# A change to a kernel

A Trainium2 kernel in Tile for eight cores. Each change is traced through the code before it is run; then its result is given, and at the end why.

## The inputs

From the reference program:

~~~python
kernel_name = 'mk_xattn_ffn_d1_seqx_r8_de2672'
~~~

The reference program's inputs, by name, type and shape, before any split over the cores:

~~~text
x: bfloat16 [32, 64, 256]
ctx_1024: bfloat16 [32, 64, 128]
fside_BxSx2_0: bfloat16 [32, 64, 2]
L0_xattn_Wq: bfloat16 [256, 256]
L0_xattn_Wkv: bfloat16 [128, 512]
L0_xattn_Wout: bfloat16 [256, 256]
L0_xattn_bout: bfloat16 [256]
L0_ffn_gamma: bfloat16 [256]
L0_ffn_beta: bfloat16 [256]
L0_ffn_mu: bfloat16 [256, 16, 128]
L0_ffn_scale: bfloat16 [1]
L0_ffn_W1: bfloat16 [16, 256, 64]
L0_ffn_b1: bfloat16 [16, 64]
L0_ffn_W2: bfloat16 [16, 64, 256]
L0_ffn_b2: bfloat16 [16, 256]
~~~

## The kernel

This version passes the check below.

~~~python
import math
from contextlib import ExitStack
import concourse.bass as bass
from concourse import mybir
from concourse.masks import make_identity
FP = mybir.dt.float32
BF = mybir.dt.bfloat16
ACT = mybir.ActivationFunctionType
ALU = mybir.AluOpType
AX = mybir.AxisListType
CORES = ("core_a", "core_b", "hbm")
SCALE = 1.0 / math.sqrt(8.0)
MAGIC = 1.5 * 2.0**23
def input_shard_spec():
    return {
        "x": (CORES, None, None),
        "ctx_1024": (CORES, None, None),
        "fside_BxSx2_0": (CORES, None, None),
    }
def kernel(tc, ins, outs):
    nc = tc.nc
    out = outs[0][:, :, :]
    ins = {n: h[(slice(None),) * len(h.shape)] for n, h in ins.items()}
    with ExitStack() as es:
        es.enter_context(nc.allow_low_precision(reason="bf16 operands"))
        es.enter_context(nc.allow_non_contiguous_dma(reason="small vectors"))
        sb = es.enter_context(tc.sbuf_pool(name="sb", bufs=1))
        ps = es.enter_context(tc.psum_pool(name="ps", bufs=1))
        def T(shape, dt, name):
            return sb.tile(shape, dt, name=name)
        def PA(shape, dt=FP, name="pa"):
            return ps.tile(shape, dt, name=name, tag="a", bufs=4)
        def PB(shape, dt=FP, name="pb"):
            return ps.tile(shape, dt, name=name, tag="b", bufs=2)
        every = T([128, 2, 8, 256], BF, "every")
        osb = T([128, 2, 256], BF, "osb")
        ccx = es.enter_context(
            tc.collective(replica_groups=[list(range(8))], shared_outs=[every[:]], sems=2)
        )
        es.enter_context(tc.manual_schedule())
        def load(name, shape, src):
            tl = T(shape, BF, name)
            nc.sync.dma_start(out=tl[:], in_=src)
            return tl
        x = load("x", [128, 2, 256], ins["x"].flatten().rearrange("(t p d) -> p t d", p=128, d=256))
        posr = load("posr", [128, 2, 2], ins["fside_BxSx2_0"].flatten().rearrange("(t q p) -> q t p", t=2, p=2))
        ctx = load("ctx", [128, 2, 128], ins["ctx_1024"].flatten().rearrange("(t p d) -> p t d", p=128, d=128))
        wkv = load("wkv", [128, 512], ins["L0_xattn_Wkv"])
        wq = load("wq", [128, 2, 256], ins["L0_xattn_Wq"].rearrange("(k p) n -> p k n", p=128))
        muv = ins["L0_ffn_mu"].rearrange("(k p) e s -> p k (e s)", p=128)
        mu = [load(f"mu{c}", [128, 2, 1024], muv[:, :, 1024 * c:1024 * c + 1024]) for c in range(2)]
        wo = T([128, 2, 256], BF, "wo")
        wov = ins["L0_xattn_Wout"].rearrange("(pr hp d) n -> hp pr d n", hp=2, d=8)
        for hp in range(2):
            nc.sync.dma_start(out=wo[:, hp, :], in_=wov[hp])
        bout = load("bout", [1, 256], ins["L0_xattn_bout"].unsqueeze(0))
        scl = load("scl", [128, 1], ins["L0_ffn_scale"].unsqueeze(0).to_broadcast([128, 1]))
        gam = load("gam", [128, 2], ins["L0_ffn_gamma"].rearrange("(k p) -> p k", p=128))
        bet = load("bet", [128, 2], ins["L0_ffn_beta"].rearrange("(k p) -> p k", p=128))
        b1 = load("b1", [1, 1024], ins["L0_ffn_b1"].flatten().unsqueeze(0))
        w1v = ins["L0_ffn_W1"].rearrange("e (k p) h -> k p e h", p=128)
        w1 = [load(f"w1{k}", [128, 16, 64], w1v[k]) for k in range(2)]
        b2 = load("b2", [16, 256], ins["L0_ffn_b2"])
        w2 = load("w2", [128, 8, 256], ins["L0_ffn_W2"].rearrange("(pr two) h d -> (two h) pr d", two=2))
        nc.scalar.preload_act_table_set("trig_and_small")
        ident = T([128, 128], BF, "ident")
        make_identity(nc, ident[:])
        ones = T([128, 512], BF, "ones")
        nc.vector.memset(ones[:], 1.0)
        eps = T([128, 3], FP, "eps")
        nc.vector.memset(eps[:, 2:3], -0.5)
        nc.vector.memset(eps[:, 0:1], 1e-30)
        nc.vector.memset(eps[:, 1:2], 10.0 * math.log(2.0))
        fcon = T([128, 2, 2, 2], FP, "fcon")
        for h in range(2):
            f = (1.0, 0.01)[h] / (2.0 * math.pi)
            nc.vector.memset(fcon[:, 1, h, 0:1], -f)
            nc.vector.memset(fcon[:, 1, h, 1:2], f)
            nc.vector.memset(fcon[:, 0, h, :], f)
        fil = PA([128, 512], name="fil")
        for _ in range(7):
            nc.tensor.matmul(fil[:], lhsT=ones[:, 0:128], rhs=ones[:], start=True, stop=True)
        vbf = T([128, 1152], BF, "vb")
        nc.vector.memset(vbf[:].bitcast(FP), 0.0)
        vb = vbf[:].rearrange("p (t h b d) -> p t h b d", t=2, h=32, b=2)
        for b in range(2):
            nc.vector.memset(vb[64 * b:64 * b + 64, :, :, b, 8], 1.0)
        mask = T([128, 4], FP, "mask")
        nc.vector.tensor_reduce(
            out=mask[:], in_=ident[:].rearrange("p (g h d) -> p h g d", g=4, h=4, d=8), axis=AX.XY, op=ALU.add
        )
        mask4 = T([128, 4, 64], BF, "mask4")
        nc.vector.tensor_copy(mask4[:], mask[:].unsqueeze(2).to_broadcast([128, 4, 64]))
        ysb = T([128, 2, 16, 65], BF, "ysb")
        nc.gpsimd.memset(ysb[:, :, :, 64], 1.0)
        st = T([128, 2, 6], FP, "st")
        mv = T([128, 2, 2], FP, "mv")
        rs = T([128, 2], FP, "rs")
        u = T([128, 2, 4, 4], FP, "u")
        kk = T([128, 2, 4, 4], FP, "kk")
        def norm1(t):
            nc.vector.bn_stats(st[:, t], x[:, t])
            nc.vector.bn_aggr(mv[:, t], st[:, t])
            nc.vector.tensor_scalar(rs[:, t:t + 1], mv[:, t, 1:2], 1e-5, None, op0=ALU.add)
            nc.gpsimd.tensor_tensor(rs[:, t:t + 1], rs[:, t:t + 1], eps[:, 2:3], op=ALU.pow)
        norm1(0)
        nc.vector.tensor_tensor(
            u[:], posr[:].rearrange("q t p -> q (t p)").unsqueeze(1).unsqueeze(3).to_broadcast([128, 2, 4, 4]),
            fcon[:].rearrange("q c h m -> q c (h m)").unsqueeze(2).to_broadcast([128, 2, 4, 4]), op=ALU.mult,
        )
        nc.vector.tensor_scalar(u[:, 0], u[:, 0], 0.25, None, op0=ALU.add)
        nc.vector.tensor_scalar(kk[:], u[:], MAGIC, MAGIC, op0=ALU.add, op1=ALU.subtract)
        nc.vector.tensor_tensor(u[:], u[:], kk[:], op=ALU.subtract)
        norm1(1)
        th = T([128, 2, 2, 16, 8], BF, "th")
        for t in range(2):
            nc.scalar.activation(
                th[:, t],
                u[:, :, 2 * t:2 * t + 2].rearrange("q c p j -> q c (p j)").unsqueeze(2).to_broadcast([128, 2, 16, 8]),
                ACT.Sin, scale=2.0 * math.pi,
            )
        nc.scalar.preload_act_table_set("natural_log_exp_and_others")
        wks = T([128, 256], BF, "wks")
        wv = wkv[:, 0:256].rearrange("p (n m) -> p n m", m=2)
        nc.gpsimd.tensor_copy(wks[:].rearrange("p (n m) -> p n m", m=2), wv[:, :, ::-1])
        wqs = T([128, 2, 256], BF, "wqs")
        wv = wq[:].rearrange("p k (n m) -> p k n m", m=2)
        nc.gpsimd.tensor_copy(wqs[:].rearrange("p k (n m) -> p k n m", m=2), wv[:, :, :, ::-1])
        ctp = PA([128, 256], BF, name="ctp")
        for t in range(2):
            nc.tensor.transpose(ctp[:, 128 * t:128 * t + 128], ctx[:, t], ident[:])
        ctT = T([128, 256], BF, "ctT")
        nc.vector.tensor_copy(ctT[:], ctp[:])
        xn = T([128, 2, 256], BF, "xn")
        xtp = PB([128, 2, 2, 128], BF, name="xtp")
        xnT = T([128, 2, 2, 128], BF, "xnT")
        tabp = PB([128, 2, 2, 128], BF, name="tabp")
        tab = T([128, 2, 2, 128], BF, "tab")
        def norm_x(t):
            nc.vector.tensor_scalar(xn[:, t], x[:, t], mv[:, t, 0:1], rs[:, t:t + 1], op0=ALU.subtract, op1=ALU.mult)
        def table(t, eng):
            for c in range(2):
                nc.tensor.transpose(tabp[:, t, c], th[:, t, c].rearrange("p r d -> p (r d)"), ident[:])
            eng(tab[:, t], tabp[:, t])
        def flip_x(t, eng):
            for k in range(2):
                nc.tensor.transpose(xtp[:, t, k], xn[:, t, 128 * k:128 * k + 128], ident[:])
            eng(xnT[:, t], xtp[:, t])
        def k_proj(t):
            kp = PA([128, 2, 2, 128], name="kp")
            for c in range(2):
                for hf in range(2):
                    nc.tensor.matmul(
                        kp[:, c, hf], lhsT=(wkv, wks)[c][:, 128 * hf:128 * hf + 128],
                        rhs=ctT[:, 128 * t:128 * t + 128], start=True, stop=True,
                    )
            return kp
        def q_proj(t):
            qp = PA([128, 2, 2, 128], name="qp")
            for c in range(2):
                for hf in range(2):
                    for k in range(2):
                        nc.tensor.matmul(
                            qp[:, c, hf], lhsT=(wq, wqs)[c][:, k, 128 * hf:128 * hf + 128], rhs=xnT[:, t, k],
                            start=k == 0, stop=k == 1,
                        )
            return qp
        def rope(raw, t, name):
            ab = T([128, 2, 2, 128], BF, f"{name}ab{t}")
            r = T([128, 2, 128], BF, f"{name}r{t}")
            if t:
                rb = T([128, 2, 2, 128], BF, f"{name}raw{t}")
                nc.scalar.copy(rb[:], raw[:])
                raw = rb
            nc.vector.tensor_tensor(
                ab[:], raw[:], tab[:, t].unsqueeze(2).to_broadcast([128, 2, 2, 128]), op=ALU.mult
            )
            nc.vector.tensor_tensor(r[:], ab[:, 0], ab[:, 1], op=ALU.add)
            return r
        def spread(t):
            qbd = T([128, 4, 4, 64], BF, f"qbd{t}")
            nc.vector.tensor_tensor(
                qbd[:], qrs[t][:].rearrange("p f (b q) -> p (f b) q", b=2).unsqueeze(2).to_broadcast([128, 4, 4, 64]),
                mask4[:].unsqueeze(1).to_broadcast([128, 4, 4, 64]), op=ALU.mult,
            )
            return qbd
        rzs, krs, qrs, qbds = [None] * 2, [None] * 2, [None] * 2, [None] * 2
        norm_x(0)
        table(0, nc.vector.tensor_copy)
        kp0 = k_proj(0)
        flip_x(0, nc.vector.tensor_copy)
        norm_x(1)
        krs[0] = rope(kp0, 0, "k")
        table(1, nc.scalar.copy)
        qp0 = q_proj(0)
        flip_x(1, nc.scalar.copy)
        kp1 = k_proj(1)
        qp1 = q_proj(1)
        vp = PB([128, 2, 256], name="vp")
        for t in range(2):
            nc.tensor.matmul(vp[:, t], lhsT=ctT[:, 128 * t:128 * t + 128], rhs=wkv[:, 256:512], start=True, stop=True)
        qrs[0] = rope(qp0, 0, "q")
        qbds[0] = spread(0)
        krs[1] = rope(kp1, 1, "k")
        qrs[1] = rope(qp1, 1, "q")
        for b in range(2):
            sl = slice(64 * b, 64 * b + 64)
            nc.scalar.copy(
                vb[sl, :, :, b, 0:8].rearrange("p t h d -> p (t h) d"),
                vp[sl].rearrange("p t (h d) -> p (t h) d", d=8),
            )
        qbds[1] = spread(1)
        sclf = T([128, 1], FP, "sclf")
        nc.gpsimd.tensor_copy(sclf[:], scl[:])
        gb = T([128, 2, 2], FP, "gb")
        nc.gpsimd.tensor_scalar(gb[:, 0], gam[:], (1.0 + 1e-5) ** -0.5, 0.0, op0=ALU.mult, op1=ALU.add)
        nc.gpsimd.tensor_copy(gb[:, 1], bet[:])
        x1 = T([128, 2, 256], FP, "x1")
        xh = T([128, 2, 256], BF, "xh")
        lnT = T([128, 2, 2, 128], BF, "lnT")
        nT = T([128, 2, 2, 128], BF, "nT")
        st2 = T([128, 2, 6], FP, "st2")
        mv2 = T([128, 2, 2], FP, "mv2")
        rs2 = T([128, 2], FP, "rs2")
        pts = [T([128, 4, 2, 4, 64], BF, f"pt{t}") for t in range(2)]
        rzs = [T([128, 16, 2], FP, f"rz{t}") for t in range(2)]
        ats = [T([128, 2, 16, 8], BF, f"at{t}") for t in range(2)]
        atTs = [T([128, 2, 2, 64], BF, f"atT{t}") for t in range(2)]
        sqs = [T([128, 2, 128], BF, f"sq{t}") for t in range(2)]
        rns = [T([128, 128], FP, f"rn{t}") for t in range(2)]
        rnbs = [T([128, 128], BF, f"rnb{t}") for t in range(2)]
        def score(t, g):
            s = PA([128, 2, 256], name="s")
            gs = slice(32 * g, 32 * g + 32)
            for hf in range(2):
                for bb in range(2):
                    nc.tensor.matmul(
                        s[64 * bb:64 * bb + 64, hf], lhsT=krs[t][gs, hf, 64 * bb:64 * bb + 64],
                        rhs=qbds[t][gs, 2 * hf + bb].rearrange("p h q -> p (h q)"), start=True, stop=True,
                    )
            nc.scalar.activation(pts[t][:, g].rearrange("p f h q -> p f (h q)"), s[:], ACT.Exp, scale=SCALE)
        def residual(t):
            big = PB([128, 1024], name="avop")
            nc.tensor.matmul(big[:, 512:768], lhsT=ones[0:1, 0:128], rhs=bout[:], start=True, stop=False)
            nc.tensor.matmul(big[:, 512:768], lhsT=ident[:], rhs=x[:, t], start=False, stop=False)
            return big
        def weigh(t, g, big):
            av = big[:, 0:288].rearrange("p (r c) -> p r c", c=18)
            for pr in (2 * g, 2 * g + 1, 2 * g + 8, 2 * g + 9):
                for hp in range(2):
                    nc.tensor.matmul(
                        av[64 * hp:64 * hp + 64, pr],
                        lhsT=pts[t][:, g, pr // 8, 2 * (pr % 2) + hp],
                        rhs=vb[:, t, 2 * pr + hp].rearrange("p b d -> p (b d)"),
                        start=True, stop=True,
                    )
        def middle(t, big):
            av = big[:, 0:288].rearrange("p (r b d) -> p r b d", b=2, d=9)
            atp = big[:, 320:448].bitcast(BF).rearrange("p (b h q) -> p b h q", b=2, h=2)
            op = big[:, 512:768]
            nc.vector.reciprocal(rzs[t][:], av[:, :, :, 8])
            nc.vector.tensor_tensor(
                ats[t][:].rearrange("p b r d -> p r b d"), av[:, :, :, 0:8],
                rzs[t][:].unsqueeze(3).to_broadcast([128, 16, 2, 8]), op=ALU.mult,
            )
            for bb in range(2):
                nc.tensor.transpose(
                    atp[:, bb].rearrange("p h q -> p (h q)"), ats[t][:, bb].rearrange("p r d -> p (r d)"), ident[:]
                )
            yield
            nc.vector.tensor_copy(atTs[t][:].rearrange("p h b q -> p b h q"), atp)
            for hp in range(2):
                nc.tensor.matmul(
                    op, lhsT=atTs[t][:, hp].rearrange("p b q -> p (b q)"), rhs=wo[:, hp], start=False, stop=hp == 1
                )
            yield
            nc.vector.bn_stats(st2[:, t], op)
            nc.vector.bn_aggr(mv2[:, t], st2[:, t])
            nc.vector.tensor_scalar(rs2[:, t:t + 1], mv2[:, t, 1:2], 1e-10 / (1.0 + 1e-5), None, op0=ALU.add)
            nc.gpsimd.tensor_tensor(rs2[:, t:t + 1], rs2[:, t:t + 1], eps[:, 2:3], op=ALU.pow)
            yield
            nc.vector.tensor_scalar(xh[:, t], op, mv2[:, t, 0:1], rs2[:, t:t + 1], op0=ALU.subtract, op1=ALU.mult)
            nc.scalar.copy(x1[:, t], op)
            tp = PA([128, 2, 128], BF, name="tp")
            for k in range(2):
                nc.tensor.transpose(tp[:, k], xh[:, t, 128 * k:128 * k + 128], ident[:])
            yield
            nc.scalar.activation(lnT[:, t, 0], tp[:, 0], ACT.Identity, scale=gb[:, 0, 0:1], bias=gb[:, 1, 0:1])
            nc.vector.tensor_scalar(lnT[:, t, 1], tp[:, 1], gb[:, 0, 1:2], gb[:, 1, 1:2], op0=ALU.mult, op1=ALU.add)
            nc.vector.tensor_tensor(sqs[t][:], lnT[:, t], lnT[:, t], op=ALU.mult)
            ss = PA([128, 128], name="ss")
            for k in range(2):
                nc.tensor.matmul(ss[:], lhsT=ones[:, 0:128], rhs=sqs[t][:, k], start=k == 0, stop=k == 1)
            nc.scalar.activation(rns[t][:], ss[:], ACT.Ln, scale=2.0**20, bias=eps[:, 0:1])
            nc.scalar.activation(rnbs[t][:], rns[t][:], ACT.Exp, scale=-0.5, bias=eps[:, 1:2])
            yield
            nc.vector.scalar_tensor_tensor(
                nT[:, t], rnbs[t][:].unsqueeze(1).to_broadcast([128, 2, 128]), 1e12, lnT[:, t],
                op0=ALU.min, op1=ALU.mult,
            )
            yield
        def expert_in(t):
            yp = PB([128, 16, 64], name="yp")
            for c in range(2):
                o = yp[:, 8 * c:8 * c + 8].rearrange("p e h -> p (e h)")
                nc.tensor.matmul(o, lhsT=ones[0:1, 0:128], rhs=b1[:, 512 * c:512 * c + 512], start=True, stop=False)
                for k in range(2):
                    nc.tensor.matmul(
                        o, lhsT=lnT[:, t, k], rhs=w1[k][:, 8 * c:8 * c + 8].rearrange("p e h -> p (e h)"),
                        start=False, stop=k == 1,
                    )
            nc.scalar.copy(ysb[:, t, :, 0:64], yp[:])
        musq = [T([128, 2, 1024], BF, f"musq{c}") for c in range(2)]
        mun = T([128, 2, 2048], BF, "mun")
        rmus = [T([128, 8], FP, f"rmu{c}") for c in range(2)]
        rmubs = [T([128, 8], BF, f"rmub{c}") for c in range(2)]
        for c in range(2):
            nc.gpsimd.tensor_tensor(musq[c][:], mu[c][:], mu[c][:], op=ALU.mult)
        def mu_norms(c):
            mss = PA([128, 8], name="mss")
            for j in range(8):
                for k in range(2):
                    nc.tensor.matmul(
                        mss[:, j:j + 1], lhsT=musq[c][:, k, 128 * j:128 * j + 128], rhs=ones[:, 0:1],
                        start=k == 0, stop=k == 1,
                    )
            nc.scalar.activation(rmus[c][:], mss[:], ACT.Ln, scale=2.0**20, bias=eps[:, 0:1])
            nc.scalar.activation(rmus[c][:], rmus[c][:], ACT.Exp, scale=-0.5, bias=eps[:, 1:2])
            nc.vector.tensor_scalar(rmubs[c][:], rmus[c][:], 1e12, sclf[:], op0=ALU.min, op1=ALU.mult)
        def mu_scale(c):
            rb = PA([128, 8, 128], BF, name="rb")
            for j in range(8):
                nc.tensor.transpose(rb[:, j], rmubs[c][:, j:j + 1].to_broadcast([128, 128]), ident[:])
            for k in range(2):
                nc.vector.tensor_tensor(
                    mun[:, k, 1024 * c:1024 * c + 1024], mu[c][:, k], rb[:].rearrange("p a b -> p (a b)"), op=ALU.mult
                )
        cc = T([128, 2, 16, 128], BF, "cc")
        dd = T([128, 2, 16, 128], BF, "dd")
        hn = T([128, 2, 16, 2, 64], BF, "hn")
        hh = T([128, 2, 16, 2, 64], BF, "hh")
        HG = ((0, 6), (6, 12), (12, 16))
        rzh = [[T([128, 2, e1 - e0], FP, f"rzh{t}{e0}") for e0, e1 in HG] for t in range(2)]
        dzb = [T([128, 16], BF, f"dzb{t}") for t in range(2)]
        rcs = [T([128, 2], FP, f"rc{t}") for t in range(2)]
        zTs = [T([16, 128], BF, f"zT{t}") for t in range(2)]
        def logits(t, c):
            lp = PA([128, 4, 128], name="lp")
            for j in range(4):
                e = 4 * c + j
                for k in range(2):
                    nc.tensor.matmul(
                        lp[:, j], lhsT=mun[:, k, 128 * e:128 * e + 128], rhs=nT[:, t, k], start=k == 0, stop=k == 1
                    )
            return lp
        def soft(t, c):
            nc.scalar.activation(cc[:, t, 4 * c:4 * c + 4], logits(t, c)[:], ACT.Exp)
        def flip(t, c):
            dp = PA([128, 8, 128], BF, name="dp")
            for j in range(8):
                nc.tensor.transpose(dp[:, j], cc[:, t, 8 * c + j], ident[:])
            nc.vector.tensor_copy(dd[:, t, 8 * c:8 * c + 8], dp[:])
        def hidden(t, g):
            e0, e1 = HG[g]
            n = e1 - e0
            hp = PB([128, 2, 512], name="hp")
            hv = hp[:, :, 0:65 * n].rearrange("p b (e h) -> p b e h", e=n)
            for e in range(e0, e1):
                for bb in range(2):
                    bs = slice(64 * bb, 64 * bb + 64)
                    nc.tensor.matmul(hv[:, bb, e - e0], lhsT=dd[bs, t, e], rhs=ysb[bs, t, e], start=True, stop=True)
            rz = rzh[t][g]
            nc.vector.reciprocal(rz[:], hv[:, :, :, 64])
            nc.vector.tensor_tensor(
                hn[:, t, e0:e1].rearrange("p e b h -> p b e h"), hv[:, :, :, 0:64],
                rz[:].unsqueeze(3).to_broadcast([128, 2, n, 64]), op=ALU.mult,
            )
        def zsum(t):
            zp = PA([128, 16], name="zp")
            for e in range(16):
                nc.tensor.matmul(zp[:, e:e + 1], lhsT=cc[:, t, e], rhs=ones[:, 0:1], start=True, stop=True)
            nc.vector.tensor_copy(dzb[t][:], zp[:])
            nc.vector.tensor_reduce(out=rcs[t][:, 0:1], in_=zp[:], axis=AX.X, op=ALU.add)
            nc.vector.reciprocal(rcs[t][:, 1:2], rcs[t][:, 0:1])
            ztp = PA([16, 128], BF, name="ztp")
            nc.tensor.transpose(ztp[:], dzb[t][:], ident[:])
            nc.vector.tensor_copy(zTs[t][:], ztp[:])
        def gelu(t, g):
            sl = slice(*HG[g])
            nc.scalar.activation(hh[:, t, sl], hn[:, t, sl], ACT.Gelu)
        def mix(t):
            gp = PB([128, 8, 128], name="gp")
            gs = T([128, 8, 128], BF, f"gs{t}")
            fp = PA([128, 256], name="fp")
            nc.tensor.matmul(fp[:], lhsT=zTs[t][:], rhs=b2[:], start=True, stop=False)
            def expand(e0, e1):
                for e in range(e0, e1):
                    for bb in range(2):
                        o = 64 * (e % 2)
                        nc.tensor.matmul(
                            gp[o:o + 64, e // 2, 64 * bb:64 * bb + 64], lhsT=hh[:, t, e, bb],
                            rhs=cc[:, t, e, 64 * bb:64 * bb + 64], start=True, stop=True,
                        )
            def fold(r0, r1):
                for r in range(r0, r1):
                    nc.tensor.matmul(fp[:], lhsT=gs[:, r], rhs=w2[:, r], start=False, stop=r == 7)
            expand(0, 8)
            nc.vector.tensor_copy(gs[:, 0:4], gp[:, 0:4])
            expand(8, 16)
            nc.vector.tensor_copy(gs[:, 4:8], gp[:, 4:8])
            fold(0, 4)
            fold(4, 8)
            nc.vector.scalar_tensor_tensor(osb[:, t], fp[:], rcs[t][:, 1:2], x1[:, t], op0=ALU.mult, op1=ALU.add)
        def send(t):
            inc = ccx.remote_dma_broadcast_einops(
                every[:, t], osb[:, t], remote_sem=ccx.sems[t], repeat="R p f -> S p R f"
            )
            ccx.wait_inc(ccx.sems[t], inc, acquire=[every[:, t]])
            nc.sync.dma_start(
                out=out.flatten().rearrange("(r t p d) -> t p r d", t=2, p=128, d=256)[t], in_=every[:, t]
            )
        ok = T([128, 65], BF, "ok")
        clip = T([128, 2, 32], FP, "clip")
        clis = T([128, 1], FP, "clis")
        cnt = T([1, 1], FP, "cnt")
        bad = T([1, 1], mybir.dt.int32, "bad")
        def guard(t):
            r = rzs[t][:].rearrange("p a b -> p (a b)")
            nc.gpsimd.tensor_scalar(clip[:, t], r, 1e-30, 1e25, op0=ALU.max, op1=ALU.min)
            nc.vector.tensor_tensor(ok[:, 32 * t:32 * t + 32], clip[:, t], r, op=ALU.is_equal)
        def verdict():
            okp = PA([1, 65], name="okp")
            nc.tensor.matmul(okp[:], lhsT=ones[:, 0:1], rhs=ok[:], start=True, stop=True)
            nc.vector.tensor_reduce(out=cnt[:], in_=okp[:], axis=AX.X, op=ALU.add)
            nc.vector.tensor_scalar(bad[:], cnt[:], 128.0 * 65 - 0.5, None, op0=ALU.is_lt)
        pb = T([128, 4, 2, 64], BF, "pb")
        pd = T([128, 4, 2, 64], FP, "pd")
        pm = T([128, 4, 2], FP, "pm")
        cm = T([128, 6], FP, "cm")
        cs = T([128, 4, 512], BF, "cs")
        def slow_score(t, g):
            gs = slice(32 * g, 32 * g + 32)
            s = PA([128, 4, 2, 64], name="ws")
            for j in range(4):
                hf, h2 = j // 2, j % 2
                for bb in range(2):
                    nc.tensor.matmul(
                        s[:, j, bb], lhsT=qbds[t][gs, 2 * hf + bb, 2 * h2:2 * h2 + 2].rearrange("p h q -> p (h q)"),
                        rhs=krs[t][gs, hf, 64 * bb:64 * bb + 64], start=True, stop=True,
                    )
            nc.vector.tensor_reduce(out=pm[:], in_=s[:], axis=AX.X, op=ALU.max)
            nc.vector.tensor_tensor(
                pd[:], s[:], pm[:].unsqueeze(3).to_broadcast([128, 4, 2, 64]), op=ALU.subtract
            )
            nc.scalar.activation(pb[:], pd[:], ACT.Exp, scale=SCALE)
            wp = PA([128, 4, 128], BF, name="wp")
            for j in range(4):
                nc.tensor.transpose(wp[:, j], pb[:, j].rearrange("p b k -> p (b k)"), ident[:])
            nc.vector.tensor_copy(pts[t][:, g].rearrange("p f (a h) q -> p (f a) (h q)", a=2), wp[:])
        def slow_soft(t, c):
            lp = logits(t, c)
            lv = lp[:].rearrange("p e (b q) -> p e b q", b=2)
            nc.vector.tensor_reduce(out=pm[:], in_=lv, axis=AX.X, op=ALU.max)
            nc.vector.tensor_tensor(pd[:], lv, pm[:].unsqueeze(3).to_broadcast([128, 4, 2, 64]), op=ALU.subtract)
            nc.scalar.activation(
                cc[:, t, 4 * c:4 * c + 4].rearrange("p e (b q) -> p e b q", b=2), pd[:], ACT.Exp
            )
        def slow_combine(t):
            ls = [PA([128, 512], name="lt") for _ in range(4)]
            for c in range(4):
                for k in range(2):
                    nc.tensor.matmul(
                        ls[c][:], lhsT=nT[:, t, k], rhs=mun[:, k, 512 * c:512 * c + 512], start=k == 0, stop=k == 1
                    )
                nc.vector.tensor_reduce(out=cm[:, c:c + 1], in_=ls[c][:], axis=AX.X, op=ALU.max)
            nc.vector.tensor_reduce(out=cm[:, 4:5], in_=cm[:, 0:4], axis=AX.X, op=ALU.max)
            nc.vector.tensor_scalar(cm[:, 5:6], cm[:, 4:5], -1.0, None, op0=ALU.mult)
            for c in range(4):
                nc.scalar.activation(cs[:, c], ls[c][:], ACT.Exp, bias=cm[:, 5:6])
            for c in range(4):
                wp = PA([128, 4, 128], BF, name="wc")
                for j in range(4):
                    nc.tensor.transpose(wp[:, j], cs[:, c, 128 * j:128 * j + 128], ident[:])
                nc.vector.tensor_copy(cc[:, t, 4 * c:4 * c + 4], wp[:])
        def slow(t):
            for g in range(4):
                slow_score(t, g)
            big = residual(t)
            for g in range(4):
                weigh(t, g, big)
            for _ in middle(t, big):
                pass
            expert_in(t)
            for c in range(4):
                slow_soft(t, c)
            for c in range(2):
                flip(t, c)
            for g in range(3):
                hidden(t, g)
            slow_combine(t)
            zsum(t)
        nc.vector.tensor_scalar(clis[:], sclf[:], -40.0, 40.0, op0=ALU.max, op1=ALU.min)
        nc.vector.tensor_tensor(ok[:, 64:65], clis[:], sclf[:], op=ALU.is_equal)
        for g in range(4):
            score(0, g)
        big0 = residual(0)
        weigh(0, 0, big0)
        weigh(0, 1, big0)
        for g in range(3):
            score(1, g)
        weigh(0, 2, big0)
        weigh(0, 3, big0)
        score(1, 3)
        m0 = middle(0, big0)
        next(m0)
        next(m0)
        big1 = residual(1)
        m1 = middle(1, big1)
        for g in range(4):
            weigh(1, g, big1)
        next(m0)
        mu_norms(0)
        next(m1)
        next(m0)
        mu_scale(0)
        next(m1)
        next(m0)
        expert_in(0)
        next(m1)
        mu_norms(1)
        next(m0)
        guard(0)
        guard(1)
        next(m1)
        mu_scale(1)
        soft(0, 0)
        soft(0, 1)
        next(m1)
        flip(0, 0)
        soft(0, 2)
        soft(0, 3)
        expert_in(1)
        next(m1)
        flip(0, 1)
        verdict()
        soft(1, 0)
        hidden(0, 0)
        soft(1, 1)
        hidden(0, 1)
        flip(1, 0)
        soft(1, 2)
        hidden(0, 2)
        soft(1, 3)
        zsum(0)
        flip(1, 1)
        flag = nc.values_load(bad[:], min_val=0, max_val=1)
        for g in range(3):
            hidden(1, g)
        zsum(1)
        with tc.If(flag > 0):
            slow(0)
            slow(1)
        for t in range(2):
            for g in range(3):
                gelu(t, g)
        mix(0)
        send(0)
        mix(1)
        send(1)
~~~

## The check

Each version is built for the chip and then run in the instruction-level simulator with its race detector on. The run must end, and the outputs must be finite and agree with the reference within bounds. A version can fail by a data race, a semaphore race, a deadlock, NaN or inf, wrong values, a read of memory that it has not written, or a refusal by the build. The simulator fills memory that was never written with NaN and refuses most reads of bytes that still belong to an earlier tile. Tile gives a tile its slot at its first write; tiles of one tag take their slots in the order in which the code first writes them, while other ready work may be reordered; a deadlock over slots is found when the kernel is built. The race detector takes semaphore waits and drains, with what follows from them, as order. Queue order serves between TensorE's matmuls and transposes, except in the row-tile case below; on another engine it does not order a compute instruction's write after an earlier compute instruction's read, whatever the distance. It also counts as data races, when nothing orders them, two engines on one PSUM bank and 32-partition quadrant, reads included; two matmuls from different row tiles of one tiling mode into one bank and quadrant; and two Pool instructions in which different Q7 cores both read or both write the same 16 partitions, the cores being counted from each operand's start partition. A wait on an engine's compute instruction covers its earlier compute instructions. Most reads of SBUF or PSUM bytes last written under another tensor's name are refused, padding included.

## Change 1, to the kernel above

~~~diff
--- before.py
+++ after.py
@@ -42,8 +42,8 @@
             tl = T(shape, BF, name)
             nc.sync.dma_start(out=tl[:], in_=src)
             return tl
+        posr = load("posr", [128, 2, 2], ins["fside_BxSx2_0"].flatten().rearrange("(t q p) -> q t p", t=2, p=2))
         x = load("x", [128, 2, 256], ins["x"].flatten().rearrange("(t p d) -> p t d", p=128, d=256))
-        posr = load("posr", [128, 2, 2], ins["fside_BxSx2_0"].flatten().rearrange("(t q p) -> q t p", t=2, p=2))
         ctx = load("ctx", [128, 2, 128], ins["ctx_1024"].flatten().rearrange("(t p d) -> p t d", p=128, d=128))
         wkv = load("wkv", [128, 512], ins["L0_xattn_Wkv"])
         wq = load("wq", [128, 2, 256], ins["L0_xattn_Wq"].rearrange("(k p) n -> p k n", p=128))
@@ -67,7 +67,8 @@
         make_identity(nc, ident[:])
         ones = T([128, 512], BF, "ones")
         nc.vector.memset(ones[:], 1.0)
-        eps = T([128, 3], FP, "eps")
+        eps = T([128, 4], FP, "eps")
+        nc.vector.memset(eps[:, 3:4], 1e-10)
         nc.vector.memset(eps[:, 2:3], -0.5)
         nc.vector.memset(eps[:, 0:1], 1e-30)
         nc.vector.memset(eps[:, 1:2], 10.0 * math.log(2.0))
@@ -103,7 +104,6 @@
             nc.vector.bn_aggr(mv[:, t], st[:, t])
             nc.vector.tensor_scalar(rs[:, t:t + 1], mv[:, t, 1:2], 1e-5, None, op0=ALU.add)
             nc.gpsimd.tensor_tensor(rs[:, t:t + 1], rs[:, t:t + 1], eps[:, 2:3], op=ALU.pow)
-        norm1(0)
         nc.vector.tensor_tensor(
             u[:], posr[:].rearrange("q t p -> q (t p)").unsqueeze(1).unsqueeze(3).to_broadcast([128, 2, 4, 4]),
             fcon[:].rearrange("q c h m -> q c (h m)").unsqueeze(2).to_broadcast([128, 2, 4, 4]), op=ALU.mult,
@@ -111,7 +111,7 @@
         nc.vector.tensor_scalar(u[:, 0], u[:, 0], 0.25, None, op0=ALU.add)
         nc.vector.tensor_scalar(kk[:], u[:], MAGIC, MAGIC, op0=ALU.add, op1=ALU.subtract)
         nc.vector.tensor_tensor(u[:], u[:], kk[:], op=ALU.subtract)
-        norm1(1)
+        norm1(0)
         th = T([128, 2, 2, 16, 8], BF, "th")
         for t in range(2):
             nc.scalar.activation(
@@ -126,11 +126,13 @@
         wqs = T([128, 2, 256], BF, "wqs")
         wv = wq[:].rearrange("p k (n m) -> p k n m", m=2)
         nc.gpsimd.tensor_copy(wqs[:].rearrange("p k (n m) -> p k n m", m=2), wv[:, :, :, ::-1])
-        ctp = PA([128, 256], BF, name="ctp")
-        for t in range(2):
-            nc.tensor.transpose(ctp[:, 128 * t:128 * t + 128], ctx[:, t], ident[:])
+        norm1(1)
         ctT = T([128, 256], BF, "ctT")
-        nc.vector.tensor_copy(ctT[:], ctp[:])
+        def flip_ctx():
+            ctp = PA([128, 256], BF, name="ctp")
+            for t in range(2):
+                nc.tensor.transpose(ctp[:, 128 * t:128 * t + 128], ctx[:, t], ident[:])
+            nc.vector.tensor_copy(ctT[:], ctp[:])
         xn = T([128, 2, 256], BF, "xn")
         xtp = PB([128, 2, 2, 128], BF, name="xtp")
         xnT = T([128, 2, 2, 128], BF, "xnT")
@@ -185,12 +187,16 @@
             )
             return qbd
         rzs, krs, qrs, qbds = [None] * 2, [None] * 2, [None] * 2, [None] * 2
+        def warm(ap, n):
+            for _ in range(n):
+                nc.tensor.matmul(ap, lhsT=ones[:, 0:128], rhs=ones[:, 0:ap.shape[-1]], start=True, stop=True)
+        table(0, nc.vector.tensor_copy)
+        flip_ctx()
         norm_x(0)
-        table(0, nc.vector.tensor_copy)
         kp0 = k_proj(0)
         flip_x(0, nc.vector.tensor_copy)
+        krs[0] = rope(kp0, 0, "k")
         norm_x(1)
-        krs[0] = rope(kp0, 0, "k")
         table(1, nc.scalar.copy)
         qp0 = q_proj(0)
         flip_x(1, nc.scalar.copy)
@@ -210,10 +216,12 @@
                 vp[sl].rearrange("p t (h d) -> p (t h) d", d=8),
             )
         qbds[1] = spread(1)
+        musq = [T([128, 2, 1024], BF, f"musq{c}") for c in range(2)]
+        nc.gpsimd.tensor_tensor(musq[0][:], mu[0][:], mu[0][:], op=ALU.mult)
         sclf = T([128, 1], FP, "sclf")
         nc.gpsimd.tensor_copy(sclf[:], scl[:])
         gb = T([128, 2, 2], FP, "gb")
-        nc.gpsimd.tensor_scalar(gb[:, 0], gam[:], (1.0 + 1e-5) ** -0.5, 0.0, op0=ALU.mult, op1=ALU.add)
+        nc.gpsimd.tensor_copy(gb[:, 0], gam[:])
         nc.gpsimd.tensor_copy(gb[:, 1], bet[:])
         x1 = T([128, 2, 256], FP, "x1")
         xh = T([128, 2, 256], BF, "xh")
@@ -276,11 +284,10 @@
             yield
             nc.vector.bn_stats(st2[:, t], op)
             nc.vector.bn_aggr(mv2[:, t], st2[:, t])
-            nc.vector.tensor_scalar(rs2[:, t:t + 1], mv2[:, t, 1:2], 1e-10 / (1.0 + 1e-5), None, op0=ALU.add)
-            nc.gpsimd.tensor_tensor(rs2[:, t:t + 1], rs2[:, t:t + 1], eps[:, 2:3], op=ALU.pow)
+            nc.scalar.activation(rs2[:, t:t + 1], mv2[:, t, 1:2], ACT.Ln, bias=eps[:, 3:4], scale=1.0 + 1e-5)
+            nc.scalar.activation(rs2[:, t:t + 1], rs2[:, t:t + 1], ACT.Exp, scale=-0.5)
             yield
             nc.vector.tensor_scalar(xh[:, t], op, mv2[:, t, 0:1], rs2[:, t:t + 1], op0=ALU.subtract, op1=ALU.mult)
-            nc.scalar.copy(x1[:, t], op)
             tp = PA([128, 2, 128], BF, name="tp")
             for k in range(2):
                 nc.tensor.transpose(tp[:, k], xh[:, t, 128 * k:128 * k + 128], ident[:])
@@ -293,6 +300,7 @@
                 nc.tensor.matmul(ss[:], lhsT=ones[:, 0:128], rhs=sqs[t][:, k], start=k == 0, stop=k == 1)
             nc.scalar.activation(rns[t][:], ss[:], ACT.Ln, scale=2.0**20, bias=eps[:, 0:1])
             nc.scalar.activation(rnbs[t][:], rns[t][:], ACT.Exp, scale=-0.5, bias=eps[:, 1:2])
+            nc.scalar.copy(x1[:, t], op)
             yield
             nc.vector.scalar_tensor_tensor(
                 nT[:, t], rnbs[t][:].unsqueeze(1).to_broadcast([128, 2, 128]), 1e12, lnT[:, t],
@@ -310,12 +318,10 @@
                         start=False, stop=k == 1,
                     )
             nc.scalar.copy(ysb[:, t, :, 0:64], yp[:])
-        musq = [T([128, 2, 1024], BF, f"musq{c}") for c in range(2)]
         mun = T([128, 2, 2048], BF, "mun")
         rmus = [T([128, 8], FP, f"rmu{c}") for c in range(2)]
         rmubs = [T([128, 8], BF, f"rmub{c}") for c in range(2)]
-        for c in range(2):
-            nc.gpsimd.tensor_tensor(musq[c][:], mu[c][:], mu[c][:], op=ALU.mult)
+        nc.gpsimd.tensor_tensor(musq[1][:], mu[1][:], mu[1][:], op=ALU.mult)
         def mu_norms(c):
             mss = PA([128, 8], name="mss")
             for j in range(8):
@@ -331,10 +337,13 @@
             rb = PA([128, 8, 128], BF, name="rb")
             for j in range(8):
                 nc.tensor.transpose(rb[:, j], rmubs[c][:, j:j + 1].to_broadcast([128, 128]), ident[:])
-            for k in range(2):
-                nc.vector.tensor_tensor(
-                    mun[:, k, 1024 * c:1024 * c + 1024], mu[c][:, k], rb[:].rearrange("p a b -> p (a b)"), op=ALU.mult
-                )
+            for i in range(2):
+                for k in range(2):
+                    nc.vector.tensor_tensor(
+                        mun[:, k, 1024 * c + 512 * i:1024 * c + 512 * i + 512], mu[c][:, k, 512 * i:512 * i + 512],
+                        rb[:, 4 * i:4 * i + 4].rearrange("p a b -> p (a b)"), op=ALU.mult,
+                    )
+                yield
         cc = T([128, 2, 16, 128], BF, "cc")
         dd = T([128, 2, 16, 128], BF, "dd")
         hn = T([128, 2, 16, 2, 64], BF, "hn")
@@ -512,57 +521,67 @@
         weigh(0, 3, big0)
         score(1, 3)
         m0 = middle(0, big0)
-        next(m0)
-        next(m0)
         big1 = residual(1)
         m1 = middle(1, big1)
-        for g in range(4):
-            weigh(1, g, big1)
         next(m0)
+        warm(big1[:, 0:288], 2)
+        weigh(1, 0, big1)
+        weigh(1, 1, big1)
+        next(m0)
+        weigh(1, 2, big1)
+        weigh(1, 3, big1)
         mu_norms(0)
         next(m1)
         next(m0)
-        mu_scale(0)
+        s0 = mu_scale(0)
+        next(s0)
         next(m1)
         next(m0)
+        next(m1)
+        next(s0, None)
+        next(m0)
         expert_in(0)
+        mu_norms(1)
         next(m1)
-        mu_norms(1)
         next(m0)
-        guard(0)
-        guard(1)
-        next(m1)
-        mu_scale(1)
+        s1 = mu_scale(1)
         soft(0, 0)
         soft(0, 1)
+        next(s1)
         next(m1)
+        next(s1, None)
         flip(0, 0)
         soft(0, 2)
         soft(0, 3)
+        next(m1)
         expert_in(1)
-        next(m1)
         flip(0, 1)
+        hidden(0, 0)
+        guard(0)
+        guard(1)
         verdict()
         soft(1, 0)
-        hidden(0, 0)
+        hidden(0, 1)
         soft(1, 1)
-        hidden(0, 1)
+        hidden(0, 2)
         flip(1, 0)
         soft(1, 2)
-        hidden(0, 2)
+        zsum(0)
         soft(1, 3)
-        zsum(0)
+        flag = nc.values_load(bad[:], min_val=0, max_val=1)
+        with tc.If(flag > 0):
+            slow(0)
+        for g in range(3):
+            gelu(0, g)
+        hidden(1, 0)
         flip(1, 1)
-        flag = nc.values_load(bad[:], min_val=0, max_val=1)
-        for g in range(3):
-            hidden(1, g)
+        hidden(1, 1)
+        hidden(1, 2)
         zsum(1)
         with tc.If(flag > 0):
-            slow(0)
             slow(1)
-        for t in range(2):
-            for g in range(3):
-                gelu(t, g)
+        for g in range(3):
+            gelu(1, g)
         mix(0)
         send(0)
         mix(1)
~~~

### Trace

1. The hunks, in order.
 - The `posr` load moves ahead of `x`.
 - `eps` grows to [128, 4]; column 3 is 1e-10.
 - `norm1(0)` moves after the `u` arithmetic, and `norm1(1)` after the two swapping Pool copies.
 - The `ctx` transposes become `flip_ctx()`, PSUM tag a.
 - `warm` is added; `table(0)`, `flip_ctx`, `norm_x` and `rope` are reordered.
 - `musq[0]` is computed earlier, and `gb[:, 0]` becomes a plain copy of `gam`.
 - `rs2` comes from Ln and Exp on ScalarE, no longer from a Pool power.
 - The `x1` copy moves to stage five of `middle`.
 - `mu_scale` becomes a generator of two halves.
 - The main sequence is reordered, and the `If` splits in two with `gelu(0, …)` between.

2. Loads and `eps`. `posr` and `x` are separate tiles with unchanged sources, so their order carries no data. Column 3 is written by `nc.vector.memset(eps[:, 3:4], 1e-10)` before any reader, under the name `eps`.

3. `norm1`. Does `rs` exist before `norm_x(0)`? `norm1(0)` follows the last `u` subtraction and `norm1(1)` follows `wqs`; both precede `table(0)` and `norm_x(0)`. The Pool power starts every operand at partition 0, so each Q7 core keeps its own 16 partitions. `st` and `mv` are indexed by `t`, so the two calls do not overlap.

4. Opening order. `ctT` is allocated before `flip_ctx` and written inside it. `k_proj(0)` reads `ctT` later, and `vp` later still. `rope(kp0, 0, "k")` reads `tab[:, 0]` from `table(0)`. `q_proj(0)` needs `xnT[:, 0]`, which `flip_x(0, …)` gives before it. `flip_x(1, …)` needs `norm_x(1)`, two calls earlier. Tag a is written as fil, ctp, kp0, qp0, kp1, qp1 with four slots: kp1 needs fil gone and qp1 needs ctp gone. Their last readers come earlier in the code. Tag b is first written as tabp, xtp, vp, big0, big1, and the order tabp before xtp is unchanged.

5. `musq` and `gb`. The list is now created before `mu_norms`, and `musq[1]` is written where both were before. No second tile of the same name is made. `gb[:, 0]` is [128, 2] from `gam` [128, 2], bf16 to fp32 in SBUF, legal on Pool.

6. Does the factor dropped from `gb` change the values? Before: gamma·(1+1e-5)^-0.5·(var + 1e-10/(1+1e-5))^-0.5, which is gamma·((1+1e-5)·var + 1e-10)^-0.5. After: Ln with `scale=1.0 + 1e-5` and bias 1e-10, then Exp with scale -0.5, gives ((1+1e-5)·var + 1e-10)^-0.5, and gamma multiplies later. The two are equal. The Trainium skill's ScalarE page gives ACTIVATE as func(scale·in + bias) and one set holding both exp and ln, the set preloaded here. The Exp error of about 165 ULP is far below bf16 spacing. The pair is a same-engine write then read of `rs2`; both are plain Tile accesses to one tile, so its dependency tracking covers them.

7. `x1` at stage five. `op` sits in bank 1 of `big` (fp32 columns 512 to 767 start at byte 2048). Its last matmul is in stage two, so nothing writes it between stages three and five. The question is whether `yp` wants the slot too early. `expert_in(0)` follows the fifth `next(m0)`, and `expert_in(1)` follows the sixth `next(m1)`. Both `x1` copies are therefore emitted first, and no cycle forms.

8. `warm(big1[:, 0:288], 2)`. The output is 288 fp32 columns, 1152 bytes, all in bank 0; `rhs=ones[:, 0:288]` fits the 512. `residual(1)` has left an open group in bank 1. Can the `start=True` clear its bits? The PSUM page of the Trainium skill limits a clear to the bank that contains the output, so bank 1 keeps its group. `weigh(1, …)` then rewrites all 16·18 = 288 columns on both 64-partition halves with `start=True`. Contraction is 128 rows for warm and weigh alike, so row tiles do not differ, and TensorE queue order serves.

9. `residual(1)` now precedes the first `next(m0)`. big1 takes the slot that vp left, while big0 keeps the other. vp's readers, the `vb` copies on ScalarE, are emitted long before. It closes.

10. Counting nexts. m0: stage 1 before warm; 2 after `weigh(1, 1)`; 3 and 4 around `next(s0)`; 5 before `expert_in(0)`; 6 after `mu_norms(1)`. m1: 1 after all four weighs and `mu_norms(0)`; 2 after `next(s0)`; 3; 4 after `mu_norms(1)`; 5 after `next(s1)`; 6 before `expert_in(1)`. Each generator has six yields, so no StopIteration occurs. `lnT[:, 0]` precedes `expert_in(0)`, and `nT[:, 0]` precedes `soft(0, 0)`.

11. `mu_scale` halves. c=0, i=0 writes mun 0:512 and i=1 writes 512:1024; c=1 gives 1024:1536 and 1536:2048. `soft(0, 0)` and `soft(0, 1)` read below 1024, after `next(s0, None)`. `soft(0, 2)` and `soft(0, 3)` read from 1024 on, after `next(s1, None)`. Every column is written before its read.

12. Does rb held over a yield jam tag a? The order is mss0, rb0, tp0, ss0, mss1, tp1, lp, lp, rb1, ss1, dp, lp, lp. tp1 reuses rb0's slot, whose second half is already emitted. ss1 needs a slot, and tp1's is free by then, since the `lnT` lines of the same stage read it first. The last lp needs a slot too, and rb1's is finished by `next(s1, None)`. No wait points forward.

13. Tail. `hidden(0, 0)` follows both flips of t=0. `flip(1, 0)` follows `soft(1, 0)` and `soft(1, 1)`. `hidden(1, 0)` reads experts 0 to 5, covered by `flip(1, 0)`; `hidden(1, 1)` and `hidden(1, 2)` follow `flip(1, 1)`. `guard` reads `rzs` of both tiles, and column 64 of `ok` was written earlier, so `verdict` reads a full [128, 65]. `bad` is written before `values_load`.

14. Two `If` blocks. `slow(0)` rewrites only index-0 state plus the scratch `pm`, `pd`, `pb`, `cm`, `cs`; t=1 work outside uses none of that scratch. No PSUM tile is live over either block: zp, lp(1,3) and hp(0,2) are consumed before the first, and hp(1,2) and zp(1) before the second. `gelu(0, g)` follows `slow(0)`. The Gelu set is active when the second block begins. The skill says table loads are placed per block before an activation that needs one, so the Exp inside and the Gelu after are each served. The same `flag` feeds both.

15. Weighing. Every moved read has its writer ahead under the same name, slot waits all point backward, and the arithmetic is equal. The riskiest new access is `warm` in big1 beside the open group, closed by the 512-column offset that puts `op` in the other bank. A smaller doubt is the second `If` on one value. The forecast is a pass.

Verdict before the run: it passes the check (chance of passing: 88 in 100).

### Result

The version passed the check.

## Why change 1 passed

A near version deadlocked:

~~~text
concourse.bass_interp.DeadlockException: Deadlock detected!
Tile yp_536 (needed by I-537, InstMatmult from kernel.py::314) is waiting for a slot of tag 'b' of pool 'ps' (bufs=2); all of that tag's slots are held by avop_373, avop_432.
If the tiles on a line above must be live at the same time, raise bufs= for their tag or give some of them another tag.
Core 0, ins I-538, InstMatmult from kernel.py::316 deadlocked waiting for instruction I-537, InstMatmult from kernel.py::314 to start in instruction I-538
Core 0, ins I-539, InstMatmult from kernel.py::316 deadlocked waiting for instruction I-538, InstMatmult from kernel.py::316 to start in instruction I-539
[cut]
~~~

From that version to this one:

~~~diff
--- before.py
+++ after.py
@@ -301,4 +301,5 @@
             nc.scalar.activation(rns[t][:], ss[:], ACT.Ln, scale=2.0**20, bias=eps[:, 0:1])
             nc.scalar.activation(rnbs[t][:], rns[t][:], ACT.Exp, scale=-0.5, bias=eps[:, 1:2])
+            nc.scalar.copy(x1[:, t], op)
             yield
             nc.vector.scalar_tensor_tensor(
@@ -306,5 +307,4 @@
                 op0=ALU.min, op1=ALU.mult,
             )
-            nc.scalar.copy(x1[:, t], op)
             yield
         def expert_in(t):
~~~

The change moves `nc.scalar.copy(x1[:, t], op)` later in `middle`, and that is where it could most easily have broken. `op` is a view of `big`, so the copy keeps an `avop` tile alive, and tag b has only two slots.

The order of first writes in tag b is tabp, xtp, vp, big0, big1, then the yp of `expert_in(0)`. With both slots held by big0 and big1, and the written order kept on each engine by `tc.manual_schedule()`, that yp needs big0's last reader, the `x1` copy on ScalarE, to come before the `ysb` copy of `expert_in(0)` in the code. `expert_in(0)` stands right after the fifth `next(m0)`. Here the copy is the last line before the fifth `yield`, beside the Exp into `rnbs`, so it is already emitted.

In the near version the copy followed the `scalar_tensor_tensor` into `nT`, in stage six, and the sixth `next(m0)` comes after `expert_in(0)`. The message shows the result: yp_536 waits for tag 'b' while avop_373 and avop_432 hold both slots. These are likely big0 and big1, and the yp likely that of `expert_in(0)`.

The deciding rule is that under `tc.manual_schedule()` each engine keeps the written order: in the near version ScalarE reaches the `x1` copy, which frees big0, only behind `expert_in(0)`'s copy into `ysb`, which waits for that yp. The message confirms the two slots. The second yp is safe as well, because the fifth `next(m1)` precedes `expert_in(1)`.

The trace in hindsight. The forecast was right. Step 7 decided it: it named the `yp` slot and placed the `x1` copy of each tile before its `expert_in`. Step 10's count of nexts supports it.

False: step 4, "two calls earlier". `norm_x(1)` stands three calls before `flip_x(1, …)`, with `table(1, …)` and `q_proj(0)` between them. Step 4 also speaks of last readers for both fil and ctp, but fil has no reader, only its own matmuls. Neither slip changes the order on which step 4 rests. Step 12's order holds: tp1 is written by the fourth `next(m1)`, which comes after `mu_norms(1)`.

The pass settles the doubt on `warm` in the simulator only, and that on the second `If` only for the path that was executed; neither was run on a chip.

To carry over. When a change moves a read of a PSUM tile across a `yield` in a staged generator, list the first writes of that tile's tag and check that the read is still emitted before the first write that needs its slot.
